# Two convolutional linear-attention blocks over a batch of sixteen images

A Trainium2 kernel in raw Bass, and a series of changes to it. Each change is traced through the code, then its result is given.

The kernel runs five explicitly programmed queues over eight image pairs, and counted semaphores alone order them. In each block the tensor queue projects normalized pairs into PSUM, and the vector queue transposes them into the even columns of `cin`. DMAs, and for part of the first block engine copies, then fill the odd columns. The depthwise convolution runs as 24 sets of banded matmuls. The gpsimd queue builds bands in four `tband` slots, the scalar queue adds the edge variants, the tensor queue accumulates into PSUM banks and `s_grp` counts finished sets. Vector `conv_out` calls, or in the second block's first eight sets scalar `second_q_out` calls, empty the banks before attention and the final projections.

## The inputs

The reference program's inputs, by name, type and shape:

~~~text
x: float32 [16, 128, 16, 16]
L0_conv_g_norm: float32 [128]
L0_conv_q_w1: float32 [128, 128]
L0_conv_q_dw: float32 [128, 1, 3, 3]
L0_conv_k_w1: float32 [128, 128]
L0_conv_k_dw: float32 [128, 1, 3, 3]
L0_conv_v_w1: float32 [128, 128]
L0_conv_v_dw: float32 [128, 1, 3, 3]
L0_conv_out_w: float32 [128, 128]
L0_conv_g_out: float32 [128]
L1_conv_w_qkv: float32 [384, 128]
L1_conv_w_dw: float32 [384, 1, 5, 5]
L1_conv_w_pw: float32 [384, 8, 1, 1]
L1_conv_w_proj: float32 [128, 256]
L1_conv_bn_gamma: float32 [128]
L1_conv_bn_beta: float32 [128]
L1_conv_bn_mean: float32 [128]
L1_conv_bn_var: float32 [128]
~~~

## The kernel

This version passes the check below. Parts that the changes do not touch are left out, as marked.

~~~python
from contextlib import ExitStack
import concourse.bass as bass
from concourse import mybir
F32 = mybir.dt.float32
F32R = mybir.dt.float32r
I32 = mybir.dt.int32
ALU = mybir.AluOpType
ACT = mybir.ActivationFunctionType
AX = mybir.AxisListType
P = 128
C = 128
B, HH, WW = 16, 16, 16
NPOS = HH * WW
PAIRS = B // 2
PC = 2 * NPOS
XL, XH = 4, 4
CG = 8
NG = 3 * C // CG
GT = C // CG
NQ = 4
QC = C // NQ
NS = NG // 2
TS = GT // 2
HC = C // 2
UC = NS * CG
US = 256
CHUNK = 8
NC = NS // CHUNK
XQ = 4
QN = B * HH // XQ
GR = (0, 0), (0, 1), (1, 0), (1, 1)
VARIANT = 1, 0, 0, 2
# ... lines 33 to 36 left out
PITCH = 8
PAD = 16
FRONT1 = 11
X_BANKS = 0, 1, 3
SETS_AHEAD = 2
QPAIRS = TS // 2
SINGLE_SETS = 2
ROW_QUAD = 0, 1, 3, 2
GN1 = ((0, 2, 8), (2, 5, 10), (5, 8, 13))
KV_AT = 320
TSLOTS = 4
EPS = 1e-5
ATT_EPS = 1e-15
RSQRT_MAGIC = 1595932665.0
N0, N1 = -0.703952253, 0.703952253 * 2.38924456
H0, H1, H2 = 0.375, -1.25, 1.875
def conv_blocks_kernel(nc, x, g_norm, q_w1, q_dw, k_w1, k_dw, v_w1, v_dw, out_w, g_out,
                       w_qkv, w_dw, w_pw, w_proj, bn_gamma, bn_beta, bn_mean, bn_var, out):
    ctx = ExitStack()
    with ctx:
        def sb(name, shape, dt=F32):
            return ctx.enter_context(nc.sbuf_tensor(name, shape, dt))
        def sem(name):
            return ctx.enter_context(nc.semaphore(name))
# ... lines 61 to 73 left out
        rows0 = nc.dram_tensor("tap_rows0", (CG, n0), F32).ap()
        rows1 = nc.dram_tensor("tap_rows1", (CG, n1), F32).ap()
        q_rows = nc.dram_tensor("q_rows", (QPAIRS, 2 * P, 2 * B * HH), F32).ap()
# ... lines 77 to 118 left out
        with nc.sbuf_tensor("cin", [P, NC, XH, XQ, CHUNK, QN], F32) as cin:
# ... lines 120 to 125 left out
        banks = ctx.enter_context(nc.psum_tensor("bank", [P, 8, 512], F32))
# ... lines 127 to 153 left out
        s_xg0 = sem("a_first_xg_second_image_ready")
        s_xgt = sem("a_xg_transposed")
        s_nrm_t = sem("a_normed_transposed")
        s_xn = sem("a_xn_ready")
        s_lmv = sem("ln_moments_ready")
        s_ln = sem("ln_ready")
        s_nrm = sem("normed_ready")
        s_qkv = sem("qkv_unit_done")
        s_cin = sem("conv_in_unit_ready")
        s_tn = sem("inner_band_ready")
        s_tb = sem("band_ready")
        s_da = sem("odd_quads_of_first_quarters")
        s_odd = sem("last_odd_quads_copied_by_engines")
        s_db = [sem(f"last_odd_quads_of_chunk{n}") for n in range(NC)]
        s_grp = sem("conv_sets_done")
        s_ce = sem("conv_banks_free")
        s_qm = sem("a_q_max_ready")
        s_qs = sem("a_q_shifted")
        s_qe = sem("a_q_exp")
        s_qr = sem("a_q_reciprocal_ready")
        s_qn = sem("a_q_normed")
        s_kq = sem("a_kq_transposed")
        s_kn = sem("a_k_max_ready")
        s_ke = sem("a_k_exp_ready")
        s_qc = sem("a_q_channel_major")
# ... lines 179 to 202 left out
        s_num = sem("b_attn_done")
        s_div = sem("b_attn_divided")
        s_ot = sem("b_attn_transposed")
        s_half = sem("b_attn_channel_major")
        s_xb = sem("c_residual_biased")
        s_fin = sem("b_proj_done")
        s_y = sem("y_natural")
        s_out = [sem(f"out_stored_{n}") for n in ("even", "odd")]
        block = ctx.enter_context(nc.Block())
        q_channels = cpos0[:, :].rearrange("p (l h n) -> p l h n", l=XL, h=XH)
        def q_staging(m):
            return rings[:, 2 * (m % 2)].rearrange("p s (f n) -> p s (f n)", f=2)
        def tile(t, xl):
            return t[:, xl * P:(xl + 1) * P]
        def image(t, b):
            return t.rearrange("p (n y b) -> p n y b", b=2, y=HH)[:, :, :, b]
        def image3(t, b):
            return t.rearrange("p (l h y b) -> p l h y b", l=XL, h=XH, b=2)[:, :, :, :, b]
        def natural(t):
            return t.rearrange("p (y h l) -> p l h y", h=XH, l=XL)
        def over_quarters(t):
            return t.unsqueeze(1).broadcast_to([P, NQ, QC])
        def by_quarter(t):
            return t.rearrange("p (h e) -> p h e", h=NQ)
        def quad(n):
            return slice(QC * n, QC * (n + 1))
        def heads_q(n):
            return cpos[0][:, :, :, quad(n)].rearrange("p i x (h d) -> p (i x) h d", d=HD0)
        def over_heads(t, n):
            return t[:, n].unsqueeze(3).broadcast_to([P, PAIRS * XL, 2, HD0])
        def half(n):
            return slice(HC * n, HC * (n + 1))
        def kv_sums(n):
            t = bank[6][:, KV_AT:KV_AT + 2 * (QC + 1)] if n < PAIRS else bank[4][:, 0:2 * (QC + 1)]
            return t.rearrange("p (b c) -> p b c", b=2)
        def unit(n):
            return banks[:, 2 * n:2 * n + 2, :].rearrange("p b n -> p (b n)").rearrange("p (l z) -> p l z", l=XL)
        def set_banks(n):
            if n >= 2 * NS - SINGLE_SETS:
                return 2 * ((NS // 2 + n - (2 * NS - SINGLE_SETS) - SINGLE_SETS // 2) % 4)
            return 2 * (n % 4 if n < NS else n // 2 % 4)
        def paired(n):
            return NS <= n < 2 * NS - SINGLE_SETS
        def blocks(t):
            return t.rearrange("p (x c) -> p x c", c=QC)
        def odd_quads(queue, g, r, to, q, done):
            frm = to - 1 if r == 0 else (to + 1) % XH
            queue.dma_start(cin[quad(2 * g + r), :, to, q], cin[quad(2 * g + 1 - r), :, frm, q]).then_inc(done, 16)
        def both_odd_quads(queue, g, r, c):
            to, frm = (cin[quad(2 * g + n), c, :, XQ - 1] for n in (r, 1 - r))
            queue.dma_start(to[:, 1:4:2], frm[:, 2::-2] if r else frm[:, 0:3:2]).then_inc(s_db[c], 16)
        def copied_odd_quads(i, to, g, r):
            frm = to - 1 if r == 0 else (to + 1) % XH
            o = i % 2 * QN // 2
            return (cin[quad(2 * g + n), 0, t, XQ - 1, :, o:o + QN // 2] for n, t in ((r, to), (1 - r, frm)))
        @block.sync
        def _(sp):
            for n in range(4):
                sp.dma_start(xin[:, n * 1024:(n + 1) * 1024].rearrange("p (b n) -> p b n", b=4),
                             x[4 * n:4 * n + 4].rearrange("b c h w -> c b (h w)")).then_inc(s_x[n], 16)
            sp.dma_start(staging[:, 4 * C:7 * C].rearrange("p (t c) -> p t c", t=3),
                          w_qkv.rearrange("(t p) c -> p t c", t=3)).then_inc(s_w, 16)
            sp.dma_start(wproj, w_proj).then_inc(s_w, 16)
            sp.dma_start(pwst, w_pw.rearrange("(t p) c h w -> p t (c h w)", t=3)).then_inc(s_w, 16)
            for n, vec in enumerate((g_out, bn_gamma, bn_beta, bn_mean, bn_var)):
                sp.dma_start(vecs[:, n + 1:n + 2], vec.rearrange("(c a) -> c a", a=1)).then_inc(s_w, 16)
            sp.wait_ge(s_z0, 1)
            sp.dma_start(rows0, zrow0).then_inc(s_r0, 16)
            sp.wait_ge(s_z1, 1)
            sp.dma_start(rows1, zrow1).then_inc(s_r1, 16)
            def spread(rows, ks, done):
                size = NS * ks * PITCH
                for g in range(2):
                    for r in range(2):
                        for l in range(XL):
                            o = PAD + g * size + ks // 2 - 2 - l + 4 * (1 - r)
                            at = QC * (2 * g + r) + CG * l
                            sp.dma_start(taps[at:at + CG, 0:size], rows[:, o:o + size]).then_inc(done, 16)
            def odd_quads_of_block(b):
                for q in range(XQ - 1):
                    sp.wait_ge(s_cin, 2 * PAIRS * b + 4 * (q + 1))
                    for to in (1, 3):
                        for g, r in GR:
                            odd_quads(sp, g, r, to, q, s_da)
                sp.wait_ge(s_cin, 2 * PAIRS * (b + 1))
                for r in range(2 * b):
                    both_odd_quads(sp, 0, r, 0)
                for c in range(1, NC):
                    for g, r in GR:
                        both_odd_quads(sp, g, r, c)
            sp.wait_ge(s_r0, 16)
            spread(rows0, K0, s_t0)
            odd_quads_of_block(0)
            sp.wait_ge(s_r1, 16)
            sp.wait_ge(s_tn, NS)
            spread(rows1, K1, s_t1)
            odd_quads_of_block(1)
            for m in range(QPAIRS):
                sp.wait_ge(s_qev, m + 1)
                rows = q_rows[m].rearrange("(z h g o) n -> h g z o n", h=2, g=2, o=CG)
                for h in range(2):
                    for g in range(2):
                        sp.dma_start(rows[h, g], q_staging(m)[half(h), g]).then_inc(s_qrow, 16)
                sp.wait_ge(s_qrow, 16 * 4 * (m + 1))
                to = q_channels[quad(m)].rearrange("p l h n -> p l (h n)")
                for r, h0, h1 in ((1, 1, 3), (0, 0, 1), (0, 3, 4)):
                    f = B * HH * (h0 == 3)
                    frm = q_rows[m, P * r:P * (r + 1)].rearrange("(l c) n -> c l n", c=QC)[:, :, f:f + (h1 - h0) * B * HH]
                    sp.dma_start(to[:, :, h0 * B * HH:h1 * B * HH], frm).then_inc(s_qch, 16)
            for i in range(PAIRS):
                for b in range(2):
                    sp.wait_ge(s_y, 2 * i + b + 1)
                    sp.dma_start(out[2 * i + b].rearrange("c h w -> c (h w)"),
                                 ring_b[:, i % 2, b * NPOS:(b + 1) * NPOS]).then_inc(s_out[i % 2], 16)
            for n in range(2):
                sp.wait_ge(s_out[n], 16 * PAIRS)
        @block.gpsimd
        def _(pool):
            g = nc.gpsimd
            links = [0]
            def link(ins):
                links[0] += 1
                ins.then_inc(s_pool, 1)
                pool.wait_ge(s_pool, links[0])
            g.memset(mean4[:, :], 1.0 / 4)
            link(g.memset(ident[:, :], 0.0))
            g.affine_select(out=ident[:, :], in_=ident[:, :], compare_op=ALU.not_equal, fill=1.0,
                            base=0, pattern=[[-1, P]], channel_multiplier=1).then_inc(s_ident, 1)
            def block_diagonal(m, w):
                mw = m[:, :].rearrange("p (n w) -> p n w", w=w)
                link(g.affine_select(out=mw, in_=mw, compare_op=ALU.is_ge, fill=0.0, base=0,
                                     pattern=[[-w, P // w], [0, w]], channel_multiplier=1))
                return g.affine_select(out=mw, in_=mw, compare_op=ALU.is_ge, fill=0.0, base=w - 1,
                                       pattern=[[w, P // w], [0, w]], channel_multiplier=-1)
# ... lines 337 to 343 left out
            def tap_rows():
                pool.wait_ge(s_dw, 16 * 4)
                rows = zrow0[:, PAD:PAD + NG * K0 * PITCH].rearrange("c (g s k n) -> c g s k n", g=2, s=NS, k=K0)
                src = dwst0.rearrange("c (s g k n) -> c g s k n", s=NS, g=2, k=K0)
# ... lines 348 to 372 left out
            def layernorm(n):
                scale, w, less = ln_s[:, n % 2, :], lnw[:, n % 2, 0, :], lnw[:, n % 2, 1, :]
                pool.wait_ge(s_lmv, n + 1)
                if n >= 1:
                    pool.wait_ge(s_ln, n)
                rsqrt(scale, w, lnt[:, 0, :], lnt[:, 1, :],
                      (lambda: pool.wait_ge(s_nrm, n - 1)) if n >= 2 else None)
                g.tensor_tensor(out=ln_b[:, n % 2, :], in0=less, in1=scale, op=ALU.mult).then_inc(s_ln, 1)
            def fold_batchnorm():
                w, y, t = (bn_tmp[:, n:n + 1] for n in range(3))
                pool.wait_ge(s_w, 16 * 8)
                link(g.tensor_scalar(w, vecs[:, 5:6], EPS, 1.0, ALU.add, ALU.mult))
                rsqrt(bn_inv[:, :], w, y, t)
                link(g.tensor_tensor(out=t, in0=bn_inv[:, :], in1=vecs[:, 2:3], op=ALU.mult))
                g.tensor_scalar(wst[9].rearrange("p (g s e) -> p g s e", g=2, e=HD1),
                                wst[7].rearrange("p (s g e) -> p g s e", g=2, e=HD1), t, 1.0, ALU.mult, ALU.mult)
                g.tensor_scalar(wst[8], wst[8], t, 1.0, ALU.mult, ALU.mult).then_inc(s_fold, 1)
                link(g.tensor_tensor(out=w, in0=t, in1=vecs[:, 4:5], op=ALU.mult))
                g.tensor_tensor(out=bn_bias[:, :], in0=vecs[:, 3:4], in1=w, op=ALU.subtract).then_inc(s_fold, 1)
            for i in range(PAIRS):
                layernorm(i)
            def band(n, ks, weight):
                if n >= TSLOTS:
                    pool.wait_ge(s_grp, n - TSLOTS + 1)
                src = taps[:, 0:NS * ks * PITCH].rearrange("p (s k n) -> p s k n", s=NS, k=ks)[:, n % NS]
                dst = tband[:, n % TSLOTS, 0:ks * 3 * QC].rearrange("p (k v z) -> p k v z", k=ks, v=3)[:, :, 0]
                g.tensor_tensor(out=dst.rearrange("p k (x o) -> p k x o", o=CG),
                                in0=src[:, :, 0:XL].unsqueeze(3).broadcast_to([P, ks, XL, CG]),
                                in1=weight.unsqueeze(1).unsqueeze(1).broadcast_to([P, ks, XL, CG]),
                                op=ALU.mult).then_inc(s_tn, 1)
            def band0(n):
                band(n, K0, mask_c[:, :])
            def band1(n):
                band(NS + n, K1, pw[:, n, :])
            def q_shift(n):
                pool.wait_ge(s_qm, n + 1)
                g.tensor_tensor(out=heads_q(n), in0=heads_q(n), in1=over_heads(qmax, n),
                                op=ALU.subtract).then_inc(s_qs, 1)
            def q_scale(n):
                pool.wait_ge(s_qr, n + 1)
                g.tensor_tensor(out=heads_q(n), in0=heads_q(n), in1=over_heads(qsum, n),
                                op=ALU.mult).then_inc(s_qn, 1)
            pool.wait_ge(s_t0, 16 * WW)
            pool.wait_ge(s_mask, 1)
            for n in range(NS):
                if n == TSLOTS:
                    fold_batchnorm()
                band0(n)
                m = n - 2 - TSLOTS
                if m >= 0 and m % 2 == 0 and m // 2 < NQ:
                    q_shift(m // 2)
                m = n - 16
                if m >= 0 and m % 2 == 0 and m // 2 < NQ:
                    q_scale(m // 2)
            def mask_v(i, ready, values=None):
                values = blocks(cpos[2][:, i].rearrange("p x c -> p (x c)")) if values is None else blocks(values)
                for b in range(2):
                    last = g.tensor_scalar(ring_v[:, i % 2, b, :, 0:QC], values, mask_b[:, b:b + 1], 1.0,
                                           ALU.mult, ALU.mult)
                last.then_inc(ready, 1)
            pool.wait_ge(s_ce, NS)
            for step in range(PAIRS + 4):
                if step < PAIRS:
                    if step >= 2:
                        pool.wait_ge(s_cx, step - 1)
                    mask_v(step, s_vm)
                if 0 <= step - 4 < PAIRS:
                    layernorm(PAIRS + step - 4)
            for i in range(PAIRS):
                pool.wait_ge(s_vr, 2 * (i + 1))
                pool.wait_ge(s_cx, PAIRS) if i < 2 else pool.wait_ge(s_kv, i - 1)
                mask_v(i, s_v1, ring_b[:, i % 2, :])
                if i == 2:
                    pool.wait_ge(s_t1, 16 * WW)
                    pool.wait_ge(s_wte, 2)
                if 0 <= i - 2 < TSLOTS:
                    band1(i - 2)
            for n in range(TSLOTS, NS):
                band1(n)
            pool.wait_ge(s_ce, 2 * NS - TS)
            for i in range(1, PAIRS):
                pool.wait_ge(s_kv, PAIRS + i - 1)
                mask_v(i, s_v1)
        @block.scalar
        def _(act):
# ... lines 458 to 473 left out
            def normed(n, src, dst):
                act.wait_ge(s_ln, n + 1)
                for xl in range(XL):
                    last = a.activation(tile(dst, xl), tile(src, xl), ACT.Identity,
                                        scale=ln_s[:, n % 2, xl:xl + 1], bias=ln_b[:, n % 2, xl:xl + 1])
                last.then_inc(s_nrm, 1)
            def xg(i):
                if i >= 2:
                    act.wait_ge(s_xgt, i - 1)
                for b in range(2 if i else 1):
                    n = 2 * i + b
                    last = a.activation(image3(ring_a[:, i % 2, :], b), natural(xin[:, n * NPOS:(n + 1) * NPOS]),
                                        ACT.Identity, scale=gn_s[:, n:n + 1], bias=gn_b[:, n:n + 1])
                last.then_inc(s_xg, 1)
            def front_normed(i):
                if i >= 2:
                    act.wait_ge(s_nrm_t, i - 1)
                normed(i, bank[X_BANKS[i % 3]][:, :], ring_b[:, i % 2, :])
            def xn(i):
                act.wait_ge(s_nrm_t, i + 1)
                if i >= 2:
                    act.wait_ge(s_qkv, 2 * (i - 1))
                a.copy(ring_c[:, i % 2, :], bank[2][:, :]).then_inc(s_xn, 1)
            act.wait_ge(s_gn, 1)
            xg(0)
# ... lines 499 to 506 left out
                    front_normed(step - 1)
            def last_odd_quads_of_block1():
                act.wait_ge(s_cin, 2 * PAIRS * 2)
                for r in range(2):
                    both_odd_quads(act, 1, r, 0)
            def edges(n, ks):
                act.wait_ge(s_tn, n + 1)
                dst = tband[:, n % TSLOTS, 0:ks * 3 * QC].rearrange("p (k v z) -> p k v z", k=ks, v=3)
                for e in range(2):
                    last = a.activation(dst[:, :, 1 + e], dst[:, :, 0], ACT.Copy, scale=row_edge[:, e:e + 1])
                last.then_inc(s_tb, 1)
            act.wait_ge(s_mask, 1)
            for n in range(TSLOTS):
                edges(n, K0)
            act.wait_ge(s_cin, 2 * (PAIRS - 1))
            for to in (1, 3):
                for h, r in GR:
                    to_quad, from_quad = copied_odd_quads(PAIRS - 2, to, h, r)
                    a.copy(to_quad, from_quad).then_inc(s_odd, 1)
            act.wait_ge(s_cin, 2 * PAIRS)
            for r in range(2):
                to_quad, from_quad = copied_odd_quads(PAIRS - 1, 3, 1, r)
                a.copy(to_quad, from_quad).then_inc(s_odd, 1)
            act.wait_ge(s_wt, 2)
            a.copy(w1t[:, :].rearrange("p (t h e) -> p h t e", t=3, e=HD1),
                   bank[4][:, 0:3 * C].rearrange("p (h t e) -> p h t e", t=3, e=HD1))
            a.copy(w1q[:, :].rearrange("p (g s e) -> p g s e", g=2, e=HD1),
                   bank[4][:, 0:3 * C].rearrange("p (s g t e) -> p g s t e", g=2, t=3, e=HD1)[:, :, :, 0])
            for g in range(2):
                last = a.copy(pw[half(g), :, :].rearrange("p (t s) o -> p t s o", t=3),
                                  bank[5][half(g), 0:3 * C].rearrange("p (s g t o) -> p g t s o", s=TS, g=2, t=3)[:, g])
            last.then_inc(s_wte, 1)
            def residual(i):
                for b in range(2):
                    last = a.copy(image3(xres[:, i, :], b),
                                  natural(xin[:, (2 * i + b) * NPOS:(2 * i + b + 1) * NPOS]))
                last.then_inc(s_xp, 1)
            act.wait_ge(s_r1, 16)
            for n in range(NS):
                if n >= TSLOTS:
                    edges(n, K0)
                if 4 <= n < 4 + PAIRS:
                    residual(n - 4)
# ... lines 550 to 562 left out
            def q_out(i):
                if i >= 2:
                    act.wait_ge(s_o, i - 1)
                a.copy(ring_b[:, i % 2, :], bank[1][:, :]).then_inc(s_qc, 1)
            def k_out(i):
                act.wait_ge(s_kt, i + 1)
                if i >= 2:
                    act.wait_ge(s_cx, i - 1)
                a.copy(ring_c[:, i % 2, :], bank[2][:, :]).then_inc(s_kp, 1)
            def tanh(i):
                act.wait_ge(s_o, i + 1)
                if i >= 2:
                    act.wait_ge(s_pr, i - 1)
                a.activation(ring_d[:, i % 2, :], bank[4][:, :], ACT.Tanh, scale=0.5).then_inc(s_th, 1)
            def z_normed(i):
                if i == 0:
                    act.wait_ge(s_wt, 3)
                if i >= 2:
                    act.wait_ge(s_zt, i - 1)
                normed(PAIRS + i, bank[5 + i % 2][:, :], ring_e[:, i % 2, :])
# ... lines 583 to 592 left out
            def front1(i):
                act.wait_ge(s_cx, PAIRS) if i < 2 else act.wait_ge(s_kv, i - 1)
                act.wait_ge(s_o, PAIRS) if i < 2 else act.wait_ge(s_v1, i - 1)
                for n in range(2):
                    act.wait_ge(s_cin, 2 * (PAIRS + i) + n + 1)
                    at = slice(n * PC // 2, (n + 1) * PC // 2)
                    ps = unit(n)
# ... lines 600 to 603 left out
            def raw_q_out(i):
                act.wait_ge(s_qp, i + 1)
                act.wait_ge(s_pr, PAIRS) if i < 2 else act.wait_ge(s_num, i - 1)
                a.activation(ring_d[:, i % 2, :].rearrange("p (b n y) -> p b n y", b=2, y=HH),
                             bank[4][:, :].rearrange("p (n y b) -> p b n y", b=2, y=HH), ACT.Relu).then_inc(s_q1, 1)
            def second_q_out(m):
                act.wait_ge(s_grp, NS + 2 * m + 2)
                if m >= 2:
                    act.wait_ge(s_qrow, 16 * 4 * (m - 1))
                n = set_banks(NS + 2 * m)
                a.copy(q_staging(m), banks[:, n:n + 2, :]).then_inc(s_qev, 1)
            def q_out1(n):
                if n == 0:
                    act.wait_ge(s_qch, 16 * 3 * QPAIRS)
                act.wait_ge(s_num, PAIRS + n - 1)
                frm = q_channels[:, :, :, n * 2 * HH:(n + 1) * 2 * HH].rearrange("p l h (y b) -> p b (l h) y", b=2)
                for b in range(2):
                    last = a.activation(ring_d[:, n % 2, b * NPOS:(b + 1) * NPOS].rearrange("p (x y) -> p x y", y=HH),
                                        frm[:, b], ACT.Relu)
                last.then_inc(s_qc1, 1)
            def half_out(i):
                act.wait_ge(s_ot, i + 1)
                a.copy(half0[:, i, :], bank[7][:, :]).then_inc(s_half, 1)
            for step in range(FRONT1 + PAIRS + 4):
                if 0 <= step - 3 < PAIRS:
# ... lines 629 to 638 left out
                if 0 <= n + 1 < PAIRS:
                    xg1(n + 1)
                if 0 <= n - 4 < PAIRS:
                    half_out(n - 4)
                if 0 <= n < PAIRS:
                    front1(n)
                    raw_q_out(n)
                if n == PAIRS - 1:
                    last_odd_quads_of_block1()
                if 0 <= n - 4 < TSLOTS:
                    edges(NS + n - 4, K1)
                if n == PAIRS + 1:
                    second_q_out(0)
                    for k in range(2):
                        edges(NS + TSLOTS + k, K1)
            def k_relu(i):
                if i == 0:
                    act.wait_ge(s_ce, NS + TS)
                k = cpos[1][:, i].rearrange("p x c -> p (x c)")
                a.activation(k, k, ACT.Relu).then_inc(s_k1, 1)
            for n in range(TSLOTS, NS):
                if n >= TSLOTS + 2:
                    edges(NS + n, K1)
                if n in (TSLOTS + 1, TSLOTS + 3, TSLOTS + 5):
                    second_q_out((n - TSLOTS + 1) // 2)
                if n >= 2 * TS + TSLOTS:
                    k_relu(n - 2 * TS - TSLOTS)
            for i in range(PAIRS - TSLOTS, PAIRS):
                k_relu(i)
            act.wait_ge(s_fold, 2)
# ... lines 669 to 671 left out
            def half1_out(i):
                act.wait_ge(s_ot, PAIRS + i + 1)
                if i >= 2:
                    act.wait_ge(s_fin, i - 1)
                a.copy(half1[:, i % 2, :], bank[7][:, :]).then_inc(s_half, 1)
            act.wait_ge(s_grp, 2 * NS)
            for step in range(PAIRS + 3):
# ... lines 679 to 683 left out
        def _(dve):
            v = nc.vector
            links = [0]
            def link(ins, meanwhile=None):
                links[0] += 1
                n = links[0]
                ins.then_inc(s_chain, 1)
                if meanwhile:
                    meanwhile.pop(0)()
                dve.wait_ge(s_chain, n)
# ... lines 694 to 716 left out
            def spread_pointwise():
                dve.wait_ge(s_w, 16 * 8)
                for t in range(3):
                    last = v.tensor_copy(pwrep[:, t], pwst[:, t, :].unsqueeze(1).broadcast_to([P, WW, CG]))
                last.then_inc(s_bnw, 1)
            def gn_aggregate(c, b0, n):
                for b in range(b0, b0 + n):
                    last = v.bn_aggr(gmv[:, b, :], gstats[:, b, :])
                last.then_inc(s_gnv, 1)
            def gn_variance(c, b0, n, ps):
                d = gtmp[:, 1, 0:n]
                dve.wait_ge(s_gnp, 2 * c + 1)
                dve.wait_ge(s_gnv, 2 * c + 1)
                v.tensor_copy(gtmp[:, 0, 0:n], ps[:, 0:n])
                link(v.tensor_tensor(d, gmv[:, b0:b0 + n, 0], ps[:, 0:n], ALU.subtract))
                v.tensor_tensor(d, d, d, ALU.mult).then_inc(s_gnv, 1)
            def gn_read(c, n, ps):
                dve.wait_ge(s_gnp, 2 * c + 2)
                v.tensor_scalar(newt[:, 0, 0:n], ps[:, B:B + n], EPS, None, ALU.add).then_inc(s_gnr, 1)
            def gn_scale(c, b0, n, work=None):
                dve.wait_ge(s_gnr, c + 1)
                rsqrt(gn_s[:, b0:b0 + n], n, work)
                v.scalar_tensor_tensor(out=gn_b[:, b0:b0 + n], in0=gtmp[:, 0, 0:n], scalar=-1.0,
                                       in1=gn_s[:, b0:b0 + n], op0=ALU.mult, op1=ALU.mult).then_inc(s_gn, 1)
            def tile_stats(n, src, xl):
                if xl == 0:
                    if n >= 1:
                        dve.wait_ge(s_lmv, n)
                    dve.wait_ge(s_xgt, n + 1) if n < PAIRS else dve.wait_ge(s_pr, n - PAIRS + 1)
                return v.bn_stats(lstats[:, xl, :], tile(src, xl))
# ... lines 747 to 757 left out
            def conv_in(n, i, ps):
                o = i % 2 * QN // 2
                v.transpose(cin[:, :, 2 * n, i // 2, :, o:o + QN // 2],
                            ps[:, :, 0:UC].rearrange("p l (s c) -> p s l c", c=CG)).then_inc(s_cin, 1)
            def x_stats(b0, b1):
                for b in range(b0, b1):
                    if b % 4 == 0:
                        dve.wait_ge(s_x[b // 4], 16)
                    last = v.bn_stats(gstats[:, b, :], xin[:, b * NPOS:(b + 1) * NPOS])
                return last
            dve.wait_ge(s_ident, 1)
            small_masks()
# ... lines 770 to 778 left out
            for step in range(PAIRS + 3):
                work = []
                if 0 <= step - 3 < PAIRS:
                    def convert(n, i=step - 3):
                        dve.wait_ge(s_qkv, 2 * i + n + 1)
                        conv_in(n, i, unit(2 + n))
# ... lines 785 to 787 left out
                for left in work:
                    left()
                if step == 1:
                    link(x_stats(B - 2, B))
                    gn_aggregate(1, B // 2, B // 2)
                if step == 2:
                    gn_variance(1, B // 2, B // 2, bank[7])
                    gn_read(1, B // 2, bank[7])
                    gn_scale(1, B // 2, B // 2)
                if step == PAIRS + 1:
                    spread_pointwise()
            dve.wait_ge(s_cin, 2 * PAIRS)
            for to, h, r in ((1, 0, 0), (1, 0, 1), (1, 1, 0), (1, 1, 1), (3, 0, 0), (3, 0, 1)):
                to_quad, from_quad = copied_odd_quads(PAIRS - 1, to, h, r)
                v.tensor_copy(to_quad, from_quad).then_inc(s_odd, 1)
            def conv_out(n):
                dve.wait_ge(s_grp, n + 1)
                for q in range(2):
                    g = 2 * (n % TS) + q
                    to, frm = cpos[n % NS // TS], bank[set_banks(n) + q]
                    if paired(n):
                        for x in range(2):
                            last = v.transpose(to[half(x), :, :, g * CG:(g + 1) * CG],
                                               frm[half(n % 2), x * B * HH:(x + 1) * B * HH])
                    else:
                        last = v.transpose(to[:, :, :, g * CG:(g + 1) * CG], frm[:, 0:B * HH])
                last.then_inc(s_ce, 1)
            def q_max(n):
                dve.wait_ge(s_ce, 2 * n + 2)
                v.tensor_reduce(qmax[:, n], heads_q(n), op=ALU.max, axis=AX.X).then_inc(s_qm, 1)
            def q_sum(n):
                dve.wait_ge(s_qe, n + 1)
                link(v.tensor_reduce(qsum[:, n], heads_q(n), op=ALU.add, axis=AX.X))
                v.reciprocal(qsum[:, n], qsum[:, n]).then_inc(s_qr, 1)
            def k_max(i):
                dve.wait_ge(s_kq, i + 1)
                v.tensor_reduce(kneg[:, 2 * i:2 * i + 2],
                                bank[0][:, :].rearrange("p (n y b) -> p b n y", b=2, y=HH),
                                op=ALU.max, axis=AX.XY, negate=True).then_inc(s_kn, 1)
            dve.wait_ge(s_r0, 16)
# ... lines 828 to 847 left out
            def silu(i):
                dve.wait_ge(s_th, i + 1)
                v.scalar_tensor_tensor(out=ring_d[:, i % 2, :], in0=ring_d[:, i % 2, :], scalar=1.0,
                                       in1=bank[4][:, :], op0=ALU.add, op1=ALU.mult).then_inc(s_sl, 1)
            def x1(i):
                dve.wait_ge(s_zt, i + 1)
                dve.wait_ge(s_xp, i + 1)
                v.scalar_tensor_tensor(out=xres[:, i, :], in0=bank[7][:, :], scalar=vecs[:, 1:2],
                                       in1=xres[:, i, :], op0=ALU.mult, op1=ALU.add).then_inc(s_x1, 1)
            def x1_stats(i):
                dve.wait_ge(s_x1, i + 1)
                for b in range(2):
                    last = v.bn_stats(gstats[:, 2 * i + b, :], image(xres[:, i, :], b))
                for c, (i0, i1, _) in enumerate(GN1):
                    if i == i1 - 1:
                        link(last)
                        gn_aggregate(2 + c, 2 * i0, 2 * (i1 - i0))
# ... lines 865 to 939 left out
            for n in range(NS + TS, 2 * NS):
                conv_out(n)
            dve.wait_ge(s_ce, 2 * NS - TS)
            dve.wait_ge(s_kv, PAIRS - 1)
            for b in range(2):
# ... lines 945 to 947 left out
            def y(i):
                dve.wait_ge(s_fin, i + 1)
                if i >= 2:
                    dve.wait_ge(s_out[i % 2], 32 * (i // 2))
                for b in range(2):
                    v.tensor_tensor(natural(ring_b[:, i % 2, b * NPOS:(b + 1) * NPOS]),
                                    bank[2][:, b * NPOS:(b + 1) * NPOS].rearrange("p (l h y) -> p l h y", l=XL, h=XH),
                                    image3(xres[:, i, :], b), ALU.add).then_inc(s_y, 1)
# ... lines 956 to 964 left out
        def _(pe):
            t_ = nc.tensor
            def transposes(dst, src):
                for xl in range(XL):
                    last = t_.transpose(tile(dst, xl), src(xl), ident[:, :])
                return last
            def product(dst, stationary, moving, start=True, stop=True):
                return t_.matmul(dst, stationary, moving, start=start, stop=stop, skip_group_check=True)
            def gn_mean(c, k, b0, n, ps):
                pe.wait_ge(s_gnv, 2 * c + k + 1)
                if k == 0:
                    product(ps[:, 0:n], mean4[:, :], gmv[:, b0:b0 + n, 0])
                    product(ps[:, B:B + n], mean4[:, :], gmv[:, b0:b0 + n, 1], stop=False).then_inc(s_gnp, 1)
                else:
                    product(ps[:, B:B + n], mean4[:, :], gtmp[:, 1, 0:n], start=False).then_inc(s_gnp, 1)
            def units(n, rows, w, n0):
                for l in range(XL):
                    for g in range(2):
# ... lines 983 to 998 left out
            def back(i):
                pe.wait_ge(s_nrm, i + 1)
                if i >= 1:
                    pe.wait_ge(s_xn, i)
                transposes(bank[2], lambda xl: tile(ring_b[:, i % 2, :], xl)).then_inc(s_nrm_t, 1)
            def front_units(i):
                pe.wait_ge(s_xn, i + 1)
                for n in range(2):
                    if i >= 1:
                        pe.wait_ge(s_cin, 2 * (i - 1) + n + 1)
                    if i == 0 and n == 1:
                        pe.wait_ge(s_gnr, 2)
                    units(n, ring_c[:, i % 2, :], w0t, 4).then_inc(s_qkv, 1)
# ... lines 1012 to 1032 left out
            pe.wait_ge(s_w, 16 * 8)
            pe.wait_ge(s_cin, 2 * PAIRS)
            for n in range(3):
                t_.transpose(tile(bank[4], n), wst[4 + n], ident[:, :])
            for n in range(3):
                last = product(tile(bank[5], n), pwrep[:, n].rearrange("p x c -> p (x c)"), ident[:, :])
            last.then_inc(s_wt, 1)
            def conv(n, ks):
                s, band = n % NS, tband[:, n % TSLOTS, :]
                order = [ks // 2] + [k for k in range(ks) if k != ks // 2]
                pe.wait_ge(s_tb, n + 1)
                if n >= NS:
                    pe.wait_ge(s_ce, 2 * NS - TS - 8 + 2 * (n - (2 * NS - SINGLE_SETS)))
                elif s >= 4:
                    pe.wait_ge(s_ce, n - 3)
                if n == 0:
                    pe.wait_ge(s_da, (XQ - 1) * 16 * 8)
                    pe.wait_ge(s_odd, 2 * 8)
                if n in (CHUNK, 2 * CHUNK):
                    pe.wait_ge(s_db[n // CHUNK], 16 * 4)
                for k in order:
                    dy = k - ks // 2
                    lo, hi = max(0, -dy), min(HH, HH - dy)
                    for j in (0, 2, 1, 3):
                        o = (3 * k + VARIANT[j]) * QC
                        for g in range(2):
                            at = quad(j if n < NS else ROW_QUAD[j])
                            dst = bank[set_banks(n) + g][at, 0:B * HH].rearrange("p (q i n) -> p q i n", q=XQ, i=2)
                            src = cin[half(g), s // CHUNK, j, :, s % CHUNK].rearrange("p q (i n) -> p q i n", i=2)
                            last = product(dst[:, :, :, 2 * lo:2 * hi], band[half(g), o:o + QC],
                                           src[:, :, :, 2 * (lo + dy):2 * (hi + dy)],
                                           start=k == order[0], stop=k == order[-1])
                last.then_inc(s_grp, 1)
            def conv_two_sets(m):
                order = [K1 // 2] + [k for k in range(K1) if k != K1 // 2]
                pe.wait_ge(s_tb, NS + 2 * m + 2)
                if 4 <= m < 4 + QPAIRS:
                    pe.wait_ge(s_qev, m - 3)
                elif m >= 4:
                    pe.wait_ge(s_ce, NS + 2 * (m - 3) - TS)
                if m == 0:
                    pe.wait_ge(s_da, 2 * (XQ - 1) * 16 * 8)
                c = 2 * m // CHUNK
                if 2 * m % CHUNK == 0:
                    pe.wait_ge(s_db[c], (2 if c else 1) * 16 * 4)
                for k in order:
                    dy = k - K1 // 2
                    lo, hi = max(0, -dy), min(HH, HH - dy)
                    for variant, x0, x1 in ((0, 1, 3), (1, 0, 1), (2, 3, 4)):
                        at = (3 * k + variant) * QC
                        for h in range(2):
                            s = 2 * m + h
                            for g in range(2):
                                o = B * HH * (variant == 2)
                                dst = bank[set_banks(NS + 2 * m) + g][quad(2 * h + (variant == 0)), o:o + (x1 - x0) * B * HH]
                                src = cin[half(g), c, x0:x1, :, s % CHUNK].rearrange("p x q (i n) -> p (x q) i n", i=2)
                                last = product(dst.rearrange("p (x i n) -> p x i n", i=2, n=QN // 2)[:, :, :, 2 * lo:2 * hi],
                                               tband[half(g), s % TSLOTS, at:at + QC],
                                               src[:, :, :, 2 * (lo + dy):2 * (hi + dy)],
                                               start=k == order[0] and variant != 2, stop=k == order[-1])
                            if k == order[-1] and variant == 2:
                                last.then_inc(s_grp, 1)
            def kq_transpose(i):
                if i == 0:
                    pe.wait_ge(s_ce, NS - 3)
                    pe.wait_ge(s_qn, NQ)
                else:
# ... lines 1100 to 1103 left out
            for n in range(NS):
                if n == 2:
                    pe.wait_ge(s_wte, 2)
                conv(n, K0)
            kq_transpose(0)
            def k_back(i):
                pe.wait_ge(s_ke, i + 1)
                if i == 0:
                    pe.wait_ge(s_ce, NS)
                if i >= 1:
                    pe.wait_ge(s_kp, i)
                transposes(bank[2], lambda xl: tile(ring_a[:, i % 2, :], xl)).then_inc(s_kt, 1)
# ... lines 1116 to 1142 left out
            def z_transpose(i):
                pe.wait_ge(s_nrm, PAIRS + i + 1)
                if i >= 1:
                    pe.wait_ge(s_x1, i)
                transposes(bank[7], lambda xl: tile(ring_e[:, i % 2, :], xl)).then_inc(s_zt, 1)
# ... lines 1148 to 1158 left out
            def raw_q(i):
                pe.wait_ge(s_q1, i) if i else pe.wait_ge(s_gnr, 4)
                product(bank[4][:, :], w1q[:, :], ring_a[:, i % 2, :]).then_inc(s_qp, 1)
            def kv_product(n):
# ... lines 1163 to 1176 left out
                if n == PAIRS:
                    pe.wait_ge(s_ce, 2 * NS - TS)
                for x in range(2 * XL if n < PAIRS else XL):
                    for q in range(NQ):
# ... lines 1181 to 1201 left out
            def o_transpose(n):
                pe.wait_ge(s_div, n + 1)
                if n == 0:
                    pe.wait_ge(s_gnr, 5)
                else:
                    pe.wait_ge(s_half, n)
                transposes(bank[7], lambda xl: tile(ring_e[:, n % 2, :], xl)).then_inc(s_ot, 1)
            def gn_of_block1(c, k):
                i0, i1, _ = GN1[c]
                if k == 0:
                    pe.wait_ge((s_ke, s_sl, s_x1)[c], PAIRS)
                gn_mean(2 + c, k, 2 * i0, 2 * (i1 - i0), gn_sums[c])
# ... lines 1214 to 1269 left out
            def final(i, half):
                if half == 1:
                    pe.wait_ge(s_half, PAIRS + i + 1)
                elif i == 0:
                    pe.wait_ge(s_ce, 2 * NS - TS - 4)
                else:
                    pe.wait_ge(s_y, 2 * i)
# ... lines 1277 to 1293 left out
_INS = ["x", "L0_conv_g_norm", "L0_conv_q_w1", "L0_conv_q_dw", "L0_conv_k_w1", "L0_conv_k_dw", "L0_conv_v_w1",
        "L0_conv_v_dw", "L0_conv_out_w", "L0_conv_g_out", "L1_conv_w_qkv", "L1_conv_w_dw", "L1_conv_w_pw",
        "L1_conv_w_proj", "L1_conv_bn_gamma", "L1_conv_bn_beta", "L1_conv_bn_mean", "L1_conv_bn_var"]
def kernel(**inputs):
# ... lines 1298 to 1303 left out
    for name in _INS:
        a = _np.ascontiguousarray(inputs[name])
        arrays[f"in_{name}_dram"] = a
        args.append(nc.dram_tensor(f"in_{name}_dram", a.shape, _mybir.dt.from_np(a.dtype), kind="ExternalInput").ap())
    shape = inputs["x"].shape
    args.append(nc.dram_tensor("out_dram", shape, _mybir.dt.float32, kind="ExternalOutput").ap())
# ... lines 1310 to 1313 left out
~~~

## The check

Each version is built for the chip and then run in the instruction-level simulator with its race detector on. The run must end, and the outputs must be finite and agree with the reference within bounds. A version can fail by a data race (a PSUM bank conflict among them), a semaphore race, a deadlock, NaN or inf, wrong values, a read of memory that it has not written, or a refusal by the build. The simulator fills memory that was never written with NaN and refuses most reads of bytes that still belong to an earlier tile.

## Change 1, to the kernel above

~~~diff
--- before.py
+++ after.py
@@ -648,12 +648,11 @@
                 if 0 <= n - 4 < TSLOTS:
                     edges(NS + n - 4, K1)
                 if n == PAIRS + 1:
-                    second_q_out(0)
                     for k in range(2):
                         edges(NS + TSLOTS + k, K1)
             def k_relu(i):
                 if i == 0:
-                    act.wait_ge(s_ce, NS + TS)
+                    act.wait_ge(s_ce, NS + 2 * TS)
                 k = cpos[1][:, i].rearrange("p x c -> p (x c)")
                 a.activation(k, k, ACT.Relu).then_inc(s_k1, 1)
             for n in range(TSLOTS, NS):
~~~

The change removes the scalar queue's call `second_q_out(0)` and raises the `s_ce` count for which `k_relu(0)` waits from `NS + TS` to `NS + 2 * TS`. Two things are to be checked: whether `s_qev` still reaches every count for which the sync and tensor queues wait, and whether `s_ce` can reach `NS + 2 * TS` without any `edges` call queued behind `k_relu(0)`.

`second_q_out(m)` increments `s_qev` once per call. The calls left stand at `n in (TSLOTS + 1, TSLOTS + 3, TSLOTS + 5)`, which gives m = 1, 2 and 3, so three increments. The sync loop asks for `m + 1` up to 4, and `conv_two_sets(7)` asks for `m - 3`, also 4. Neither is met.

`conv_two_sets(0)` to `conv_two_sets(6)` leave `s_grp` at 24 + 14 = 38. `conv_out(38)` waits for 39. The gpsimd call `band(42)` waits for `n - TSLOTS + 1` = 39, so `s_tn` stays at 42, and the scalar call `edges(42)`, at n = 18, waits for 43. Nothing left can move.

The new count `NS + 2 * TS` is 40, the full total `2 * NS - TS`. It needs `conv_out(47)`, hence `s_grp` 48, hence `edges(47)` at n = 23, while `k_relu(0)` stands at n = 20 on the same queue: a second circle. The scalar queue stops at n = 18 first, so the missing `s_qev` increment is what halts the kernel.

Verdict: it deadlocks.

Result: the version deadlocked.

~~~text
DeadlockException: Deadlock detected!
simulate(): machine quiescent with 70 timeline(s) still parked — deadlock:
  core 0 I-1479: parked on SemWait { wait: SyncWait { sync_type: semaphore, id: 137, ant_name: Some("inner_band_ready"), wait_mode: sem_ge_imm, wait_value: Some(43), wait_reg: None }, receive_overhead_ns: 8 }
  core 0 I-1480: parked on DeviceAcquire { device: Engine { engine: Activation, component: WAIT_STAGE }, role: OTHER, parts: DeviceParts { mask: 65535, mode: 0 } }
  core 0 I-1482: parked on DeviceAcquire { device: Engine { engine: Activation, component: WAIT_STAGE }, role: OTHER, parts: DeviceParts { mask: 65535, mode: 0 } }
  core 0 I-1483: parked on DeviceAcquire { device: Engine { engine: Activation, component: WAIT_STAGE }, role: OTHER, parts: DeviceParts { mask: 65535, mode: 0 } }
[cut]
~~~

## Change 2, to the kernel above

~~~diff
--- before.py
+++ after.py
@@ -163,6 +163,8 @@
         s_tn = sem("inner_band_ready")
         s_tb = sem("band_ready")
         s_da = sem("odd_quads_of_first_quarters")
+        s_dc = sem("other_chunks_odd_quads_of_third_quarter")
+        s_oddp = sem("last_odd_quads_copied_by_gpsimd")
         s_odd = sem("last_odd_quads_copied_by_engines")
         s_db = [sem(f"last_odd_quads_of_chunk{n}") for n in range(NC)]
         s_grp = sem("conv_sets_done")
@@ -245,9 +247,10 @@
             return NS <= n < 2 * NS - SINGLE_SETS
         def blocks(t):
             return t.rearrange("p (x c) -> p x c", c=QC)
-        def odd_quads(queue, g, r, to, q, done):
+        def odd_quads(queue, g, r, to, q, done, c0=0, c1=NC):
             frm = to - 1 if r == 0 else (to + 1) % XH
-            queue.dma_start(cin[quad(2 * g + r), :, to, q], cin[quad(2 * g + 1 - r), :, frm, q]).then_inc(done, 16)
+            queue.dma_start(cin[quad(2 * g + r), c0:c1, to, q],
+                            cin[quad(2 * g + 1 - r), c0:c1, frm, q]).then_inc(done, 16)
         def both_odd_quads(queue, g, r, c):
             to, frm = (cin[quad(2 * g + n), c, :, XQ - 1] for n in (r, 1 - r))
             queue.dma_start(to[:, 1:4:2], frm[:, 2::-2] if r else frm[:, 0:3:2]).then_inc(s_db[c], 16)
@@ -281,9 +284,10 @@
             def odd_quads_of_block(b):
                 for q in range(XQ - 1):
                     sp.wait_ge(s_cin, 2 * PAIRS * b + 4 * (q + 1))
-                    for to in (1, 3):
-                        for g, r in GR:
-                            odd_quads(sp, g, r, to, q, s_da)
+                    for done, c0, c1 in ((s_da, 0, 1), (s_dc, 1, NC)) if q == XQ - 2 else ((s_da, 0, NC),):
+                        for to in (1, 3):
+                            for g, r in GR:
+                                odd_quads(sp, g, r, to, q, done, c0, c1)
                 sp.wait_ge(s_cin, 2 * PAIRS * (b + 1))
                 for r in range(2 * b):
                     both_odd_quads(sp, 0, r, 0)
@@ -412,10 +416,21 @@
                 pool.wait_ge(s_qr, n + 1)
                 g.tensor_tensor(out=heads_q(n), in0=heads_q(n), in1=over_heads(qsum, n),
                                 op=ALU.mult).then_inc(s_qn, 1)
+            def last_odd_quads():
+                done = 0
+                pool.wait_ge(s_tn, TSLOTS)
+                for i, rows in ((PAIRS - 2, GR), (PAIRS - 1, GR[2:])):
+                    pool.wait_ge(s_cin, 2 * (i + 1))
+                    for h, r in rows:
+                        to_quad, from_quad = copied_odd_quads(i, 3, h, r)
+                        g.tensor_copy(to_quad, from_quad).then_inc(s_oddp, 1)
+                        done += 1
+                        pool.wait_ge(s_oddp, done)
             pool.wait_ge(s_t0, 16 * WW)
             pool.wait_ge(s_mask, 1)
             for n in range(NS):
                 if n == TSLOTS:
+                    last_odd_quads()
                     fold_batchnorm()
                 band0(n)
                 m = n - 2 - TSLOTS
@@ -516,16 +531,16 @@
                     last = a.activation(dst[:, :, 1 + e], dst[:, :, 0], ACT.Copy, scale=row_edge[:, e:e + 1])
                 last.then_inc(s_tb, 1)
             act.wait_ge(s_mask, 1)
-            for n in range(TSLOTS):
+            edges(0, K0)
+            act.wait_ge(s_cin, 2 * (PAIRS - 1))
+            for h, r in GR:
+                to_quad, from_quad = copied_odd_quads(PAIRS - 2, 1, h, r)
+                a.copy(to_quad, from_quad).then_inc(s_odd, 1)
+            for n in range(1, TSLOTS):
                 edges(n, K0)
-            act.wait_ge(s_cin, 2 * (PAIRS - 1))
-            for to in (1, 3):
-                for h, r in GR:
-                    to_quad, from_quad = copied_odd_quads(PAIRS - 2, to, h, r)
-                    a.copy(to_quad, from_quad).then_inc(s_odd, 1)
             act.wait_ge(s_cin, 2 * PAIRS)
             for r in range(2):
-                to_quad, from_quad = copied_odd_quads(PAIRS - 1, 3, 1, r)
+                to_quad, from_quad = copied_odd_quads(PAIRS - 1, 3, 0, r)
                 a.copy(to_quad, from_quad).then_inc(s_odd, 1)
             act.wait_ge(s_wt, 2)
             a.copy(w1t[:, :].rearrange("p (t h e) -> p h t e", t=3, e=HD1),
@@ -797,7 +812,7 @@
                 if step == PAIRS + 1:
                     spread_pointwise()
             dve.wait_ge(s_cin, 2 * PAIRS)
-            for to, h, r in ((1, 0, 0), (1, 0, 1), (1, 1, 0), (1, 1, 1), (3, 0, 0), (3, 0, 1)):
+            for to, h, r in ((1, 0, 0), (1, 0, 1), (1, 1, 0), (1, 1, 1)):
                 to_quad, from_quad = copied_odd_quads(PAIRS - 1, to, h, r)
                 v.tensor_copy(to_quad, from_quad).then_inc(s_odd, 1)
             def conv_out(n):
@@ -1047,7 +1062,10 @@
                     pe.wait_ge(s_ce, n - 3)
                 if n == 0:
                     pe.wait_ge(s_da, (XQ - 1) * 16 * 8)
-                    pe.wait_ge(s_odd, 2 * 8)
+                    pe.wait_ge(s_odd, 4 + 2 + 4)
+                    pe.wait_ge(s_oddp, 4 + 2)
+                if n == CHUNK:
+                    pe.wait_ge(s_dc, 16 * 8)
                 if n in (CHUNK, 2 * CHUNK):
                     pe.wait_ge(s_db[n // CHUNK], 16 * 4)
                 for k in order:
~~~

The change splits the third quarter's odd-quad DMAs between `s_da` and a new `s_dc`, and redistributes the copied odd quads over the scalar, vector and gpsimd queues. Two things are to be checked: whether the sixteen copies still fill every quad that `s_odd` and `s_oddp` together announce, and whether every read of chunks 1 and 2 of `cin`, in both blocks, is ordered after its `s_dc` transfers.

The scalar queue copies pair 6 with `to` = 1 four times and pair 7 with `to` = 3, h = 0 twice. The vector queue copies pair 7 with `to` = 1 four times. That is 10 on `s_odd`. Gpsimd copies pair 6 with `to` = 3 four times and pair 7 with `to` = 3, h = 1 twice: 6 on `s_oddp`. All sixteen targets are distinct, `conv(0)` asks for 10 and 6, and `last_odd_quads()` stands before `band0(4)`, gpsimd's first wait on `s_grp`.

Each block puts 24 × 16 = 384 on `s_da`, as before, and 8 × 16 = 128 on `s_dc`. `conv(8)` waits for 128 before the first read of chunk 1.

In the second block `conv_two_sets(4)` waits for `s_db[1]` at 128, its full count. Those transfers are issued after the `s_dc` ones, and both kinds span 32 partitions. The Trainium skill's DMA page gives such a transfer 16 engines and lands each engine's increment after all its earlier writes. The full count therefore covers `s_dc`.

Verdict: it passes the check.

Result: the version passed the check.

## Change 3, on top of change 2

~~~diff
--- before.py
+++ after.py
@@ -1091,6 +1091,8 @@
                 if m == 0:
                     pe.wait_ge(s_da, 2 * (XQ - 1) * 16 * 8)
                 c = 2 * m // CHUNK
+                if 2 * m == CHUNK:
+                    pe.wait_ge(s_dc, 2 * 16 * 8)
                 if 2 * m % CHUNK == 0:
                     pe.wait_ge(s_db[c], (2 if c else 1) * 16 * 4)
                 for k in order:
~~~

The change makes `conv_two_sets` wait for `s_dc` to reach `2 * 16 * 8` before the first pair of sets of chunk 1. Two things are to be checked: whether `s_dc` reaches that count without needing work queued behind the wait, and whether the wait precedes every second-block read of the `cin` quads that the `s_dc` transfers write.

In each block the pass q = 2 issues eight transfers on `s_dc`, 8 × 16 = 128, so two blocks give 256, exactly `2 * 16 * 8`. In the second block these eight follow eight `s_da` transfers behind one `s_cin` wait for 28, with no wait between them. `conv_two_sets(0)` already needs `s_da` at 768, which includes those eight. `conv_two_sets(4)` first passes `s_qev` 1, from `second_q_out(0)`, which waits for `s_grp` 26. By then the sync queue has nothing left to wait for before `s_dc`.

The transfers write chunks 1 and 2, columns 1 and 3, quarter 2. By `c = 2 * m // CHUNK`, m = 0 to 3 read chunk 0 only, and m = 4 to 7 read chunk 1 behind the new wait. `conv_two_sets(8)` needs `s_ce` 26, from `conv_out(33)` after `s_grp` 34, the count of m = 0 to 4. `conv(46)` needs `s_ce` 32, later still. As 256 is the whole sum, all sixteen transfers have landed.

Verdict: it passes the check.

Result: the version passed the check.
